# A change to a kernel

A Trainium2 kernel in raw Bass. Each change is traced through the code before it is run; then its result is given, and at the end why.

## The inputs

From the reference program:

~~~python
kernel_name = 'mk_xattn_ffn_d2_seqx_r8_cf6c20'
~~~

The reference program's inputs, by name, type and shape:

~~~text
x: float32 [2, 512, 128]
ctx_1024: float32 [2, 77, 128]
L0_xattn_Wqkv: float32 [384, 128]
L0_xattn_Wout: float32 [128, 128]
L0_xattn_b_out: float32 [128]
L0_xattn_Wgate: float32 [128, 128]
L0_xattn_b_gate: float32 [128]
L0_xattn_gamma: float32 [128]
L0_xattn_beta: float32 [128]
L0_ffn_Wg: float32 [128, 8]
L0_ffn_bg: float32 [8]
L0_ffn_W1: float32 [8, 128, 512]
L0_ffn_b1: float32 [8, 512]
L0_ffn_W2: float32 [8, 512, 128]
L0_ffn_b2: float32 [8, 128]
L1_xattn_W_Q: float32 [128, 128]
L1_xattn_b_Q: float32 [128]
L1_xattn_W_K: float32 [128, 128]
L1_xattn_b_K: float32 [128]
L1_xattn_W_V: float32 [128, 128]
L1_xattn_b_V: float32 [128]
L1_xattn_W_O: float32 [128, 128]
L1_xattn_b_O: float32 [128]
L1_ffn_router_w: float32 [8, 128]
L1_ffn_w1: float32 [8, 128, 512]
L1_ffn_w2: float32 [8, 512, 128]
~~~

## The kernel

This version passes the check below. Parts that the changes do not touch are left out, as marked.

~~~python
import numpy as np
import concourse.bass as bass
from concourse import mybir
from contextlib import ExitStack
B, T, D = 2, 512, 128
KV = 77
H, DH = 16, 8
P = 128
TILES = B * T // P
TB = T // P
KP = KV + 1
Q4 = 4
BN = 128
NEAR = P * BN // T + 2
LOW = 64
ST = 3 * H // Q4 * DH
GT = 2
GROUPS = TILES // GT
GQ = GT * P
UG = H // Q4
UNITS = UG * GROUPS
AHEAD = 2
# ... lines 23 to 25 left out
FC = FF // P
SLOT = 384
SC = SLOT // P
# ... lines 29 to 32 left out
NPAIR = B * T * K2
ROW = D + 1
CAP_D = int(1.25 * B * T * K2 / E) + 1
# ... lines 36 to 42 left out
C_COS, C_SIN, C_MASK = 0, T, 2 * T
# ... lines 44 to 47 left out
C_END = C_BCOL + TB * P
R_BOUT, R_BGATE, R_BO, R_BV, R_BG, R_B2 = 0, D, 2 * D, 3 * D, 4 * D, 4 * D + E
R_END = R_B2 + E * D
V_GAMMA, V_BETA, V_BOUT, V_BQ, V_BK, V_B1 = 0, 1, 2, 3, 4, 5
# ... lines 52 to 66 stand in the diff
               (0, "queries", 3), (1, "stack", 2), (2, "stack", 3)],
              [(-1, "tokens", 0), (-1, "queries", 0), (-1, "tokens", 1), (-1, "tokens", 2), (-1, "queries", 1),
               (-1, "stack", 0), (-1, "tokens", 3), (-1, "queries", 2), (-1, "stack", 1), (0, "queries", 3),
# ... lines 70 to 76 left out
DVE_QUERIES = [[(-1, "rotated", 0), (-1, "keys", 0), (-1, "rotated", 1), (-1, "stack", 0), (-1, "rotated", 2),
                (-1, "bias", 0), (-1, "stack", 1), (0, "rotated", 3), (1, "stack", 2), (1, "stack", 3),
                (3, "keys", 1)],
               [(-1, "sum", 0), (-1, "sum", 1), (-1, "norm", 0), (-1, "sum", 2), (-1, "norm", 1),
# ... lines 81 to 86 stand in the diff
def due(steps, u):
    for name, delay in steps.items():
        g, rest = divmod(u - delay - (UG - 1), UG)
# ... lines 90 to 92 left out
        elif rest == 0 and 0 <= g < GROUPS and not (g == GROUPS - 1 and name + "3" in steps):
            yield name, g
def bias_factors():
    pos = np.arange(BN, dtype=np.float64)
    dist = np.abs(pos[None, :] - pos[:, None])
    bias = np.exp(-dist * 0.1) - dist * 0.05
# ... lines 99 to 103 left out
    over_keys = bias @ weights(KV)
    over_tokens = weights(T)
    for t in range(TB):
        first = min(max(t * P * BN // T - 1, 0), BN - NEAR)
        yield over_keys[first:first + NEAR], over_tokens[first:first + NEAR, t * P:(t + 1) * P]
def constants():
# ... lines 110 to 112 left out
    freqs = np.arange(T, dtype=np.float32)[:, None] * inv_freq.astype(np.float32)[None, :]
    lane = np.arange(P) % DH
    angle = freqs[:, lane % half].T.astype(np.float32)
    c[:, C_COS:C_COS + T] = np.cos(angle.astype(np.float64))
    c[:, C_SIN:C_SIN + T] = np.where(lane[:, None] < half, -1.0, 1.0) * np.sin(angle.astype(np.float64))
    for t, (by_key, by_token) in enumerate(bias_factors()):
        for first in (0, LOW):
# ... lines 120 to 122 left out
    own = np.where(part < ST, part // DH % Q4, part - ST)
    c[:, C_MASK:C_MASK + Q4] = own == np.arange(Q4)[None, :]
    c[:, C_IOTA:C_IOTA + E] = np.arange(E)[None, :]
# ... lines 126 to 132 stand in the diff
    ACT = mybir.ActivationFunctionType
    AX = mybir.AxisListType
    with ExitStack() as stack:
        def sb(name, shape, dt=F32):
            return stack.enter_context(nc.sbuf_tensor(name, shape, dt))
        def sem(name):
            return stack.enter_context(nc.semaphore(name))
        sent = [nc.dram_tensor(f"sent{m}", (NSLOT, ROW), F32, kind="Internal").ap() for m in range(2)]
        back = [nc.dram_tensor(f"back{m}", (NPAIR, D), F32, kind="Internal").ap() for m in range(2)]
        cst = sb("cst", [P, C_END])
        sqw = sb("sqw", [P, len(W_NAMES), D])
        col = sb("col", [P, V_END])
        row = sb("row", [P, R_END])
# ... lines 146 to 160 left out
        norm = sb("norm", [P, TILES, D])
# ... lines 162 to 167 left out
        inT = sb("inT", [P, B, T])
# ... lines 169 to 171 left out
        qhi = sb("qhi", [P, 2, GQ], F32R)
        qlo = sb("qlo", [P, 2, GQ], F32R)
# ... lines 174 to 179 left out
        qst = sb("qst", [P, UG, B * T], F32R)
# ... lines 181 to 187 left out
        spare = sb("spare", [1, 4])
        one = sb("one", [1, P])
# ... lines 190 to 196 stand in the diff
        top = sb("top", [P, TILES, 8])
        topi = sb("topi", [P, TILES, 8], U32)
# ... lines 199 to 209 left out
        wtok = sb("wtok", [P, TILES, K2])
        xe = sb("xe", [P, E, SC, ROW])
# ... lines 212 to 217 stand in the diff
        raw = hT[:].rearrange("p a f s -> p (a f s)").rearrange("p (n e f) -> p n e f", e=PIECE, f=FF)
        most = sb("most", [P, 1])
        mostu = sb("mostu", [P, 1], U32)
        wover = sb("wover", [P, TILES, E])
        overh = hT[:].rearrange("p a f s -> p (a f s)")[:, 0:FC * T].rearrange("p (f t) -> p f t", f=FC)
        ps = stack.enter_context(nc.psum_tensor("ps", [P, 8, 512], F32))
        BS, BK, BNUM, BDEN, BY, BR = 0, 2, 4, 5, 6, 7
        STACK_BANKS = [BS, BK, BY, BNUM]
        def tokens_bank(g):
            return (BR, BNUM)[g % 2]
        def queries_bank(g):
            return (BY, BDEN)[g % 2]
        def weight(name):
            return sqw[:, W_NAMES.index(name), :]
# ... lines 232 to 234 left out
        s_cst = sem("constants_loaded")
        s_cstb = sem("bias_factors_loaded")
        s_h = sem("first_norm")
        s_rows = sem("row_loads")
# ... lines 239 to 264 left out
        s_qrep = sem("q_stacked")
        s_qstA = sem("q_stack_half_ACT")
        s_qstD = sem("q_stack_half_DVE")
# ... lines 268 to 277 left out
        s_bhigh = sem("bias_factors_high")
        s_bfac = sem("bias_factors")
# ... lines 280 to 289 stand in the diff
        s_base = sem("base_ready")
        s_pair = [sem(f"pair_numbers{m}") for m in range(2)]
# ... lines 292 to 294 left out
        s_log = [sem(f"logits{m}") for m in range(2)]
# ... lines 296 to 298 left out
        s_rank = [sem(f"ranks{m}") for m in range(2)]
        s_slot = [sem(f"slots{m}") for m in range(2)]
# ... lines 301 to 328 left out
        def overflows(eng):
            eng.wait_ge(s_most, 1)
            return eng.If(eng.value_load(mostu[0:1, 0:1], min_val=0, max_val=B * T) > SLOT)
        block = stack.enter_context(nc.Block())
        @block.sync
        def _(sp):
            xt = x.rearrange("b (t p) d -> p (b t) d", p=P)
            sp.dma_start(ctxs[:], ctx.rearrange("b k d -> k b d")).then_inc(s_ctx, 16)
            for b in range(B):
                sp.dma_start(xres[:, TB * b:TB * b + TB, :], xt[:, TB * b:TB * b + TB, :]).then_inc(s_x[b], 16)
            square = sq.rearrange("p (n d) -> p n d", d=D)
            sp.dma_start(sqw[:, 0:W_FIRST, :], square[:, 0:W_FIRST, :]).then_inc(s_sq, 16)
            sp.dma_start(sqw[:, W_FIRST:, :], square[:, W_FIRST:, :]).then_inc(s_rows, 16)
# ... lines 342 to 347 stand in the diff
                                 blank[:]).then_inc(s_blank[m], 16)
                for n in range(TILES):
                    sp.dma_start(back[m][n * GQ:(n + 1) * GQ, :].rearrange("(c p) d -> p c d", p=P),
                                 blank[:, 0:K2, 0:D]).then_inc(s_blank[m], 16)
            def first_weights(m, k):
                if k >= RAWS:
                    sp.wait_ge(s_w1lo[m], k - RAWS + 1)
                w = (w1b, w1d)[m].rearrange("p (n e f) -> p n e f", e=PIECE, f=FF)
                sp.dma_start(raw[:, k % RAWS], w[:, k]).then_inc(s_w1[k], 16)
            sp.wait_ge(s_set, 2)
# ... lines 358 to 360 left out
            sp.dma_start(w2[:], w2b.rearrange("p (e c d) -> p e c d", e=E, c=FC)).then_inc(s_w2[0], 16)
# ... lines 362 to 364 left out
            for m in range(2):
                sp.wait_ge(s_sent[m], 16 * NPAIR // P)
                for e in range(E):
                    if m == 1:
                        sp.wait_ge(s_pair[0], e + 1)
                        sp.wait_ge(s_xT[0], e + 1)
                    sp.dma_start(xe[:, e, :, :], sent[m][e * SLOT:(e + 1) * SLOT, :]
                                 .rearrange("(c p) d -> p c d", p=P)).then_inc(s_xe[e], 16)
                sp.wait_ge(s_back[m], 16 * E * SC)
                for g in range(GROUPS):
                    if m == 1:
                        sp.wait_ge(s_sum[0], GT * (g + 1))
                    sp.dma_start(got[:, GT * g:GT * g + GT, :, :],
                                 back[m][g * GQ * K2:(g + 1) * GQ * K2, :].rearrange("(t p k) d -> p t k d", p=P, k=K2))\
                      .then_inc(s_got[g], 16)
                if m == 0:
                    sp.wait_ge(s_down[0], E)
                    sp.wait_ge(s_sum[0], 1)
                    for k in range(RAWS):
                        first_weights(1, k)
                    sp.dma_start(w2[:], w2d.rearrange("p (e c d) -> p e c d", e=E, c=FC)).then_inc(s_w2[1], 16)
# ... lines 386 to 388 left out
            for g in range(GROUPS):
                sp.wait_ge(s_sum[1], GT * (g + 1))
                sp.dma_start(ot[:, GT * g:GT * g + GT, :], xres[:, GT * g:GT * g + GT, :]).then_inc(s_out, 16)
            sp.wait_ge(s_out, 16 * GROUPS)
        @block.gpsimd
        def _(pool):
# ... lines 395 to 400 left out
            pool.memset(one[:], 1.0).then_inc(s_iset, 1)
# ... lines 402 to 408 left out
            def link(ins):
                step[0] += 1
                ins.then_inc(s_pool, 1)
                pool.wait_ge(s_pool, step[0])
# ... lines 413 to 423 left out
            def send(m, g):
# ... lines 425 to 433 left out
            def residual(g):
                pool.wait_ge(s_hid[1], g + 1)
                pool.tensor_tensor(base[:, of_group(g), :], xres[:, of_group(g), :], hidk[:, of_group(g), 0, 0:D],
                                   ALU.add).then_inc(s_base, 1)
# ... lines 438 to 442 left out
            def route(m):
                for u in range(UNITS + max(POOL_STEPS[m].values())):
                    if u in WEIGHT_TURNS[m]:
                        low_weights(m, WEIGHT_TURNS[m].index(u))
                    for name, g in due(POOL_STEPS[m], u):
                        if name == "deviation":
                            deviations(of_group(g))
                        elif name == "residual":
                            if m == 1:
                                residual(g)
                        else:
                            send(m, g)
            def give_back(m):
                for e in range(E):
# ... lines 457 to 459 left out
                    pool.tensor_copy(pairu[:, e, :], xe[:, e, :, D]).then_inc(s_pair[m], 1)
# ... lines 461 to 468 left out
            def rotary_sum(g):
                pool.wait_ge(s_rope, g + 1)
                q = q32[:, g % 2, :]
                pool.tensor_tensor(q, q, ropeb[:, g % 2, :], ALU.add).then_inc(s_qsum, 1)
            def low_queries(g):
                pool.wait_ge(s_qhi, g + 1)
                if g >= 2:
                    pool.wait_ge(s_qrep, g - 1)
                pool.tensor_tensor(qlo[:, g % 2, :], q32[:, g % 2, :], qhi[:, g % 2, :].bitcast(F32), ALU.subtract)\
# ... lines 478 to 491 left out
            for b in range(B):
                deviations(of_batch(b))
# ... lines 494 to 500 stand in the diff
                pool.tensor_tensor(base[:, s, :], xres[:, s, :], hid[:, s, :], ALU.add).then_inc(s_hbase, 1)
                pool.tensor_tensor(hidb[:, s, :], hid[:, s, :],
                                   row[:, R_BOUT:R_BOUT + D].unsqueeze(1).broadcast_to([P, TB, D]),
                                   ALU.subtract).then_inc(s_hbase, 1)
            pool.tensor_copy(hidk[:, :, :, D], cst[:, C_PAIR:C_PAIR + TILES * K2].rearrange("p (t k) -> p t k", k=K2))\
# ... lines 506 to 515 left out
        def _(act):
            act.dma_start(col[:], cols).then_inc(s_cst, 16)
            act.dma_start(cst[:, 0:C_BROW], consts[:, 0:C_BROW]).then_inc(s_cst, 16)
            act.dma_start(cst[:, C_BROW:C_END], consts[:, C_BROW:C_END]).then_inc(s_cstb, 16)
            act.wait_ge(s_cst, 32)
            for b in range(B):
                own = cst[ST:ST + Q4, C_MASK:C_MASK + Q4].unsqueeze(1).unsqueeze(3).broadcast_to([Q4, UG, Q4, KP])
                act.activation(kst[ST:ST + Q4, b].rearrange("p (j q) k -> p j q k", j=UG), own, ACT.Identity)\
# ... lines 524 to 527 left out
            def load_table(func, n):
                act.activation(spare[0:1, n:n + 1], one[0:1, 0:1], func)
# ... lines 530 to 533 left out
            def attention(a, u):
                if u == 0:
                    maxima(a, 0)
                g, rest = divmod(u - AHEAD - 1, UG)
# ... lines 538 to 545 left out
                        act.wait_ge(s_pv[a], u - RING + 1)
                    act.activation(probT[0:KV, u % RING].rearrange("p (i q) t -> p i (q t)", i=2),
                                   ps[0:KV, BK:BK + 2, :], ACT.Exp).then_inc(s_exp[a], 1)
# ... lines 549 to 560 stand in the diff
                act.copy(hidk[:, s, 1, 0:D], hidk[:, s, 0, 0:D]).then_inc(s_hidk[m], 1)
            def turned(m, g):
                act.wait_ge(s_hTp[m], g + 1)
                b, at = divmod(g, GROUPS // B)
                act.copy(inT[:, b, GQ * at:GQ * at + GQ], ps[:, BR, 0:GQ]).then_inc(s_hTsb[m], 1)
# ... lines 566 to 572 stand in the diff
                    for f in range(FC):
                        n = FC * e + f
# ... lines 575 to 577 left out
                        bias = col[:, V_B1 + n:V_B1 + n + 1] if m == 0 else 0.0
                        act.activation(hT[:, e % 2, f, 0:CAP[m]], ps[:, 2 + n % 4, 0:CAP[m]], ACT.Silu,
                                       bias=bias).then_inc(s_silu[m], 1)
# ... lines 581 to 584 left out
            def attention_input(a, g):
# ... lines 586 to 588 left out
                if a == 0:
                    act.activation(dst, ps[:, tokens_bank(g), 0:GQ], ACT.Identity, scale=col[:, V_GAMMA:V_GAMMA + 1],
                                   bias=col[:, V_BETA:V_BETA + 1]).then_inc(s_inT, 1)
                else:
                    act.copy(dst, ps[:, tokens_bank(g), 0:GQ]).then_inc(s_inT, 1)
            def high_queries(a, g):
                if g >= 2:
                    act.wait_ge(s_qrep, GROUPS * a + g - 1)
                if a == 0:
                    act.wait_ge(s_qsum, g + 1)
                    act.copy(qhi[:, g % 2, :], q32[:, g % 2, :]).then_inc(s_qhi, 1)
                else:
                    act.wait_ge(s_q, GROUPS + g + 1)
                    act.activation(qhi[:, g % 2, :], ps[:, queries_bank(g), 0:GQ], ACT.Identity,
                                   bias=col[:, V_BQ:V_BQ + 1]).then_inc(s_qhi, 1)
            def stack_half(a, g):
                act.wait_ge(s_qrep, GROUPS * a + g + 1)
                act.copy(*stacked(g, 0)).then_inc(s_qstA, 1)
            def query_steps(a, turn):
                for name, g in at_turn(ACT_QUERIES[a], turn):
# ... lines 609 to 616 left out
            for a in range(2):
                query_steps(a, -1)
                load_table(ACT.Exp, 2 + a)
                for u in range(UNITS + max(ACT_STEPS[a].values())):
# ... lines 621 to 624 left out
                    for name, g in due(ACT_STEPS[a], u):
                        steps[name](a, g)
# ... lines 627 to 631 left out
                if a == 0:
                    with overflows(act):
                        for e in range(E):
                            for b in range(B):
                                n = B * e + b
                                for f in range(FC):
# ... lines 638 to 640 left out
                                    act.activation(overh[:, f, :], ps[:, f, :], ACT.Silu,
                                                   bias=col[:, V_B1 + FC * e + f:V_B1 + FC * e + f + 1])\
                                       .then_inc(s_osilu, 1)
        @block.vector
        def _(dve):
            order = {s_dve: 0, s_oorder: 0}
            def link(ins, on=s_dve):
                order[on] += 1
                ins.then_inc(on, 1)
                dve.wait_ge(on, order[on])
            def variances(src, n, at, parts=P):
                for k in range(n):
                    last = dve.bn_stats(stats[0:parts, at + k, :], src[:, k, :])
                link(last)
# ... lines 655 to 658 left out
            def normed(dst, src, n, at, parts=P):
                group[0] += 1
                dve.wait_ge(s_rstd, group[0])
                for k in range(n):
                    last = dve.tensor_scalar(dst[:, k, :], src[:, k, :], mv[0:parts, at + k, 0:1],
                                             rstd[0:parts, at + k:at + k + 1], ALU.subtract, ALU.mult)
# ... lines 665 to 670 left out
            def rows_of(g):
                return slice(GT * g, GT * g + GT)
            def attended(a, g):
                dve.wait_ge(s_nd[a], g + 1)
                b, at = divmod(g, GROUPS // B)
                link(dve.reciprocal(rden, numden[:, 1]))
                dve.tensor_tensor(attT[:, b, GQ * at:GQ * at + GQ], numden[:, 0], rden, ALU.mult)\
# ... lines 678 to 687 stand in the diff
                if a == 0:
                    dve.wait_ge(s_tanh, g + 1)
                    dve.wait_ge(s_yread, g + 1)
                    link(dve.scalar_tensor_tensor(out=ytok[:, s, :], in0=norm[:, s, :], scalar=1.0, in1=ytok[:, s, :],
                                                  op0=ALU.add, op1=ALU.mult))
                    link(dve.scalar_tensor_tensor(out=xres[:, s, :], in0=ytok[:, s, :], scalar=0.5, in1=base[:, s, :],
                                                  op0=ALU.mult, op1=ALU.add))
                else:
                    dve.wait_ge(s_yz, GROUPS + g + 1)
                    bo = row[:, R_BO:R_BO + D].unsqueeze(1).broadcast_to([P, GT, D])
                    dve.tensor_tensor(ytok[:, s, :], ps[:, BY, 0:GQ].rearrange("p (t d) -> p t d", t=GT), bo, ALU.add)\
                       .then_inc(s_yread, 1)
                    dve.wait_ge(s_yread, GROUPS + g + 1)
                    link(dve.tensor_tensor(xres[:, s, :], xres[:, s, :], ytok[:, s, :], ALU.add))
                variances(xres[:, s, :], GT, GT * g)
            def hidden(m, g):
                if m == 1 and g == 0:
                    dve.wait_ge(s_sent[0], 16 * NPAIR // P)
                normed(hidk[:, rows_of(g), 0, 0:D], xres[:, rows_of(g), :], GT, GT * g).then_inc(s_hid[m], 1)
            def choose(m, g):
                s = rows_of(g)
                dve.wait_ge(s_log[m], g + 1)
                lp = ps[:, BR, 0:GT * E].rearrange("p (t e) -> p t e", t=GT)
                if m == 0:
                    bg = gbias[:].unsqueeze(1).broadcast_to([P, GT, E])
                    link(dve.scalar_tensor_tensor(out=logit[:, s, :], in0=lp, scalar=GATE_DIV, in1=bg,
                                                  op0=ALU.mult, op1=ALU.add))
                else:
                    link(dve.tensor_copy(logit[:, s, :], lp))
                for t in range(GT * g, GT * g + GT):
                    last = dve.max(top[:, t, :], logit[:, t, :])
                link(last)
# ... lines 720 to 723 left out
                dve.tensor_tensor(wdif[:, s], top[:, s, 1], top[:, s, 0], ALU.subtract).then_inc(s_dif[m], 1)
                dve.wait_ge(s_dve, order[s_dve])
                link(dve.tensor_copy(topf[:, s, :], topi[:, s, 0:K2]))
                iota = cst[:, C_IOTA:C_IOTA + E].unsqueeze(1).unsqueeze(1).broadcast_to([P, GT, K2, E])
                link(dve.tensor_tensor(pick[:, s], topf[:, s, :].unsqueeze(3).broadcast_to([P, GT, K2, E]), iota,
                                       ALU.is_equal))
                dve.tensor_tensor(picked[:, s, :], pick[:, s, 0, :], pick[:, s, 1, :], ALU.add).then_inc(s_pick[m], 1)
            def slots(m, g):
                s = rows_of(g)
                dve.wait_ge(s_rank[m], g + 1)
                rp = ps[:, BR, P:P + GT * E].rearrange("p (t e) -> p t e", t=GT)
                link(dve.tensor_tensor(ranked[:, s], pick[:, s], rp.unsqueeze(2).broadcast_to([P, GT, K2, E]), ALU.mult))
                link(dve.tensor_reduce(rank[:, s, :], ranked[:, s], AX.X, ALU.add))
                dve.tensor_scalar(over[:, s, :], rank[:, s, :], float(CAP[m]), float(NSLOT), ALU.is_ge, ALU.mult)
                link(dve.scalar_tensor_tensor(out=slot[:, s, :], in0=topf[:, s, :], scalar=float(SLOT),
                                              in1=rank[:, s, :], op0=ALU.mult, op1=ALU.add))
                dve.tensor_tensor(slotu[:, s, :], slot[:, s, :], over[:, s, :], ALU.add).then_inc(s_slot[m], 1)
# ... lines 741 to 743 left out
            def keys_and_values(a):
# ... lines 745 to 758 left out
                dve.tensor_tensor(klo[:], kT[:], khi[:].bitcast(F32), ALU.subtract).then_inc(s_ksplit, 1)
# ... lines 760 to 777 left out
            def next_context(m, g):
# ... lines 779 to 781 left out
            def next_parts(m, g):
                if g == GROUPS - 1:
                    keys_and_values(1)
            def next_keys(m, g):
# ... lines 786 to 788 left out
            steps = dict(attended=attended, projected=projected, residual=residual, hidden=hidden,
                         choose=choose, slots=slots, next_context=next_context, next_parts=next_parts,
                         next_keys=next_keys)
# ... lines 792 to 799 left out
            def low_queries(g):
                dve.wait_ge(s_qhi, GROUPS + g + 1)
                if g >= 2:
                    dve.wait_ge(s_qrep, GROUPS + g - 1)
# ... lines 804 to 806 left out
            def stack_half(a, g):
                dve.wait_ge(s_qrep, GROUPS * a + g + 1)
                dve.tensor_copy(*stacked(g, 1)).then_inc(s_qstD, 1)
            def experts(m):
                def rows(e):
# ... lines 812 to 844 left out
            def combine(m, g):
# ... lines 846 to 854 left out
                for t in tiles:
                    dve.scalar_tensor_tensor(out=xres[:, t, :], in0=got[:, t, 1, :], scalar=wtok[:, t, 1:2],
                                             in1=norm[:, t, :], op0=ALU.mult, op1=ALU.add).then_inc(s_sum[m], 1)
            def before_attention(g):
                combine(0, g)
                dve.wait_ge(s_sum[0], GT * (g + 1))
                variances(xres[:, rows_of(g), :], GT, GT * g)
            def attention_norm(g):
                normed(norm[:, rows_of(g), :], xres[:, rows_of(g), :], GT, GT * g).then_inc(s_norm, 1)
            def bias_parts():
                dve.wait_ge(s_cstb, 16)
                by_key = cst[:, C_BROW:C_BROW + TB * KP].rearrange("p (t k) -> p t k", t=TB)
                dve.tensor_copy(btok[:], cst[:, C_BCOL:C_BCOL + TB * P].rearrange("p (t k) -> p t k", t=TB)).then_inc(s_bfac, 1)
                dve.tensor_copy(bkey[:], by_key).then_inc(s_bhigh, 1)
                dve.wait_ge(s_bhigh, 1)
                dve.tensor_tensor(bkey[LOW:P], by_key[LOW:P], bkey[LOW:P].bitcast(F32), ALU.subtract).then_inc(s_bfac, 1)
# ... lines 871 to 882 left out
            dve.wait_ge(s_cst, 32)
            dve.wait_ge(s_ctxT, 1)
            dve.tensor_scalar(kinT[:], ps[:, 0, 0:B * KV].rearrange("p (b k) -> p b k", b=B),
                              col[:, V_GAMMA:V_GAMMA + 1], col[:, V_BETA:V_BETA + 1], ALU.mult, ALU.add)\
               .then_inc(s_kin, 1)
            for b in range(B):
                s = slice(TB * b, TB * b + TB)
                normed(norm[:, s, :], hid[:, s, :], TB, TB * b).then_inc(s_norm, 1)
                if b == 0:
                    keys_and_values(0)
            def query_steps(a, turn):
                for name, g in at_turn(DVE_QUERIES[a], turn):
                    if name == "sum":
                        before_attention(g)
                    elif name == "norm":
# ... lines 898 to 904 left out
                    elif name == "keys":
                        stack_keys(0, g)
# ... lines 907 to 916 stand in the diff
            experts(0)
            with overflows(dve):
                link(dve.tensor_tensor(ranked[:], pick[:], over[:].unsqueeze(3).broadcast_to([P, TILES, K2, E]),
                                       ALU.mult), s_oorder)
                link(dve.tensor_tensor(ranked[:], ranked[:], wtok[:].unsqueeze(3).broadcast_to([P, TILES, K2, E]),
                                       ALU.mult), s_oorder)
                link(dve.tensor_tensor(wover[:], ranked[:, :, 0, :], ranked[:, :, 1, :], ALU.add), s_oorder)
                link(dve.tensor_scalar(wover[:], wover[:], 1.0 / NSLOT, None, ALU.mult), s_oorder)
                for e in range(E):
                    b2 = row[:, R_B2 + e * D:R_B2 + (e + 1) * D].unsqueeze(1).broadcast_to([P, TB, D])
                    for b in range(B):
                        dve.wait_ge(s_odown, B * e + b + 1)
                        y = ytok[:, 0:TB, :]
                        dve.tensor_tensor(y, ps[:, 4, :].rearrange("p (t d) -> p t d", t=TB), b2, ALU.add)\
                           .then_inc(s_osum, 1)
                        dve.wait_ge(s_osum, B * e + b + 1)
                        for k in range(TB):
                            t = TB * b + k
                            last = dve.scalar_tensor_tensor(out=xres[:, t, :], in0=y[:, k, :], scalar=wover[:, t, e:e + 1],
                                                            in1=xres[:, t, :], op0=ALU.mult, op1=ALU.add)
                        link(last, s_oorder)
            query_steps(1, -1)
            for u in range(UNITS + max(DVE_STEPS[1].values())):
                attention(1, u)
                query_steps(1, u)
                for name, g in due(DVE_STEPS[1], u):
                    steps[name](1, g)
# ... lines 944 to 947 left out
        def _(pe):
            def warm_up(n, bank=BR):
# ... lines 950 to 956 left out
            def scores(a, u):
                b, at, j = place(u)
                if j == 0:
                    pe.wait_ge(s_qstA, GROUPS * a + u // UG + 1)
                    pe.wait_ge(s_qstD, GROUPS * a + u // UG + 1)
# ... lines 962 to 976 left out
            def shifted_scores(a, u):
                b, at, j = place(u)
                pe.wait_ge(s_pkTsb[a], u + 1)
                if u == 0:
                    pe.wait_ge(s_qstA, GROUPS * a + 2)
                    pe.wait_ge(s_qstD, GROUPS * a + 2)
# ... lines 983 to 986 left out
                for q in range(Q4):
# ... lines 988 to 990 left out
                    for i in range(GT if a == 0 else 0):
                        t = (at // P + i) % TB
                        o = GQ * (q % 2) + i * P
                        last = pe.matmul(ps[0:KP, BK + q // 2, o:o + P], bkey[0:LOW + NEAR, t, :],
                                         btok[0:LOW + NEAR, t, :], start=False, stop=(i == GT - 1))
                last.then_inc(s_st[a], 1)
            def attend(a, u):
                b, at, j = place(u)
                pe.wait_ge(s_exp[a], u + 1)
                if u == 0:
                    pe.wait_ge(s_qstA, GROUPS * (a + 1))
                    pe.wait_ge(s_qstD, GROUPS * (a + 1))
# ... lines 1003 to 1009 left out
                                         start=(j == 0), stop=(j == UG - 1))
                last.then_inc(s_pv[a], 1)
# ... lines 1012 to 1035 stand in the diff
                    pe.wait_ge(s_slot[m], g)
                if m == 1 and g == 0:
                    pe.wait_ge(s_inT, 2 * GROUPS)
                transposed(BR, lambda k: hidk[:, GT * g + k, 0, 0:D], GT).then_inc(s_hTp[m], 1)
            def logits(m, g):
                pe.wait_ge(s_hTsb[m], g + 1)
                b, at = divmod(g, GROUPS // B)
                for k in range(GT):
                    q0 = GQ * at + k * P
                    last = pe.matmul(ps[:, BR, k * E:(k + 1) * E], inT[:, b, q0:q0 + P], router[:, m, :],
                                     start=True, stop=True)
                last.then_inc(s_log[m], 1)
            def ranks(m, g):
                pe.wait_ge(s_pick[m], g + 1)
                for k in range(GT):
                    t = GT * g + k
                    for s in range(t + 1):
                        last = pe.matmul(ps[:, BR, P + k * E:P + (k + 1) * E], tri[:] if s == t else ones[:],
                                         picked[:, s, :], start=(s == 0), stop=(s == t))
                if m == 0 and g == GROUPS - 1:
                    for t in range(TILES):
                        last = pe.matmul(ps[:, BR, 2 * P:2 * P + E], ones[:], picked[:, t, :],
                                         start=(t == 0), stop=(t == TILES - 1))
                last.then_inc(s_rank[m], 1)
            def project_kv(a):
                pe.wait_ge(s_kin, a + 1)
                names = (("k0", 0), ("k0p", 256)) if a == 0 else (("k1", 0),)
                for name, at in names:
                    pe.matmul(ps[:, 2, at:at + B * KV], weight(name), kinT[:].rearrange("p b k -> p (b k)"),
                              start=True, stop=True)
                for b in range(B):
                    last = pe.matmul(ps[0:KV, 3, b * D:(b + 1) * D], kinT[:, b, :], weight(f"v{a}"),
# ... lines 1068 to 1078 left out
            def next_context(m, g):
# ... lines 1080 to 1082 left out
            def next_parts(m, g):
                if g == GROUPS - 1:
                    pe.wait_ge(s_exp[0], UNITS)
                    project_kv(1)
            def next_keys(m, g):
# ... lines 1088 to 1095 stand in the diff
                    pe.wait_ge(s_kvfree, 1)
                for j in range(UG):
                    for i, part in enumerate((qhi, qlo)):
                        last = pe.matmul(ps[0:ST, STACK_BANKS[g] + j // 2, GQ * (j % 2):GQ * (j % 2) + GQ], sel[:, i, j, :],
                                         part[:, g % 2, :], start=(i == 0), stop=(i == 1))
                last.then_inc(s_qrep, 1)
            def tokens_in(a, g):
# ... lines 1103 to 1107 left out
                transposed(tokens_bank(g), lambda k: norm[:, GT * g + k, :], GT).then_inc(s_inTp, 1)
            def project_q(a, g):
# ... lines 1110 to 1114 left out
                last = pe.matmul(ps[:, queries_bank(g), 0:GQ], weight(f"q{a}"), q, start=True, stop=True)
                if a == 0:
                    last = pe.matmul(ps[:, queries_bank(g), GQ:2 * GQ], weight("q0p"), q, start=True, stop=True)
                last.then_inc(s_q, 1)
            def query_steps(a, turn):
                for name, g in at_turn(PE_QUERIES[a], turn):
# ... lines 1121 to 1128 left out
            def attention(a):
                query_steps(a, -1)
                scores(a, 0)
                query_steps(a, 0)
                maxima(a, 0)
# ... lines 1134 to 1139 stand in the diff
                    if u + 1 < UNITS:
                        maxima(a, u + 1)
                    if u + 2 < UNITS:
                        scores(a, u + 2)
                    if AHEAD <= u < UNITS + AHEAD:
                        attend(a, u - AHEAD)
                    if u >= UNITS + AHEAD:
                        warm_up(WARM_TAIL[a], 1)
                    for name, g in due(PE_STEPS[a], u):
                        steps[name](a, g)
            def experts(m):
# ... lines 1151 to 1157 left out
                def rows_in(e):
# ... lines 1159 to 1161 left out
                    for c in range(SC):
                        n = chunk_rows(EVEN[m], c)
                        last = pe.matmul(ps[:, e % 2, c * P:c * P + n], xe[0:n, e, c, 0:D], ident[0:n, 0:n],
# ... lines 1165 to 1201 left out
            pe.wait_ge(s_sq, 16)
            project_kv(0)
# ... lines 1204 to 1210 stand in the diff
            with overflows(pe):
                for e in range(E):
# ... lines 1213 to 1237 left out
def kernel(x, ctx_1024, L0_xattn_Wqkv, L0_xattn_Wout, L0_xattn_b_out, L0_xattn_Wgate, L0_xattn_b_gate,
           L0_xattn_gamma, L0_xattn_beta, L0_ffn_Wg, L0_ffn_bg, L0_ffn_W1, L0_ffn_b1, L0_ffn_W2, L0_ffn_b2,
           L1_xattn_W_Q, L1_xattn_b_Q, L1_xattn_W_K, L1_xattn_b_K, L1_xattn_W_V, L1_xattn_b_V,
           L1_xattn_W_O, L1_xattn_b_O, L1_ffn_router_w, L1_ffn_w1, L1_ffn_w2):
# ... lines 1242 to 1245 left out
    wq, wk, wv = wqkv[:D].T, wqkv[D:2 * D].T, wqkv[2 * D:].T
    square = [grouped(wq), grouped(partner(wq)), grouped(wk), grouped(partner(wk)), wv, a["L0_xattn_Wout"].T, a["L0_xattn_Wgate"].T,
              grouped(a["L1_xattn_W_Q"]), grouped(a["L1_xattn_W_K"]), a["L1_xattn_W_V"], a["L1_xattn_W_O"]]
    b1 = a["L0_ffn_b1"].reshape(E * FC, P).T
    cols = [a["L0_xattn_gamma"][:, None], a["L0_xattn_beta"][:, None], a["L0_xattn_b_out"][:, None],
            grouped(a["L1_xattn_b_Q"][None, :]).T, grouped(a["L1_xattn_b_K"][None, :]).T, b1]
    rows = [a["L0_xattn_b_out"], a["L0_xattn_b_gate"], a["L1_xattn_b_O"], a["L1_xattn_b_V"], a["L0_ffn_bg"],
# ... lines 1253 to 1255 left out
    def down(w):
        return w.reshape(E, FC, P, D).transpose(2, 0, 1, 3).reshape(P, E * FC * D)
# ... lines 1258 to 1264 stand in the diff
    arrays = {k: np.ascontiguousarray(v) for k, v in arrays.items()}
    nc = bacc.Bacc("TRN2", target_bir_lowering=False, num_devices=1)
    args = [nc.dram_tensor(k, v.shape, mybir.dt.from_np(v.dtype), kind="ExternalInput").ap() for k, v in arrays.items()]
    out = nc.dram_tensor("out", (B, T, D), mybir.dt.float32, kind="ExternalOutput").ap()
    two_block_kernel(nc, *args, out)
    r = run_bass_kernel_spmd(nc, [arrays], core_ids=[0])
    return r.results[0]["out"]
~~~

## The check

Each version is built for the chip and then run in the instruction-level simulator with its race detector on. The run must end, and the outputs must be finite and agree with the reference within bounds. A version can fail by a data race, a semaphore race, a deadlock, NaN or inf, wrong values, a read of memory that it has not written, or a refusal by the build. The simulator fills memory that was never written with NaN and refuses most reads of bytes that still belong to an earlier tile.

## Change 1, to the kernel above

~~~diff
--- before.py
+++ after.py
@@ -52,15 +52,15 @@
 V_END = V_B1 + E * FC
 W_FIRST = 5
 W_NAMES = ["q0", "q0p", "k0", "k0p", "v0", "out0", "gate0", "q1", "k1", "v1", "o1"]
-PE_STEPS = [dict(gate3=5, project=4, gate=7, turn=9, logits=10, ranks=11, next_context=8, next_parts=10,
-                 next_keys=11, turn3=7, logits3=9, ranks3=10),
+PE_STEPS = [dict(project=4, turn=8, logits=9, ranks=10, next_context=8, next_parts=10, next_keys=11,
+                 turn3=6, logits3=8, ranks3=9),
             dict(project=4, turn=7, logits=7, ranks=9)]
-DVE_STEPS = [dict(attended=5, projected3=6, residual3=7, hidden3=9, projected=8, residual=9, hidden=10,
-                  choose=12, slots=13, next_context=11, next_parts=13, next_keys=14, choose3=11, slots3=12),
+DVE_STEPS = [dict(attended=5, projected3=6, residual3=6, hidden3=8, projected=7, residual=7, hidden=9,
+                  choose=11, slots=12, next_context=12, next_parts=13, next_keys=14, choose3=10, slots3=11),
              dict(attended=5, residual=7, hidden=8, choose=10, slots=11)]
-ACT_STEPS = [dict(projected3=4, tanh3=5, projected=5, tanh=7, copies=8, turned=9),
+ACT_STEPS = [dict(tanh3=4, tanh=5, copies=8, turned=8),
              dict(copies=9, turned=7)]
-POOL_STEPS = [dict(deviation=10, residual=12, send=15),
+POOL_STEPS = [dict(deviation=9, residual=12, send=14),
               dict(deviation=5, residual=7, send=10)]
 PE_QUERIES = [[(-1, "tokens", 0), (-1, "queries", 0), (-1, "keys", 0), (-1, "tokens", 1), (-1, "tokens", 2),
                (-1, "queries", 1), (-1, "stack", 0), (-1, "queries", 2), (-1, "tokens", 3), (-1, "stack", 1),
@@ -81,6 +81,7 @@
                 (-1, "sum", 3), (-1, "norm", 2), (-1, "norm", 3), (-1, "low", 0), (-1, "low", 1),
                 (-1, "stack", 0), (-1, "low", 2), (-1, "stack", 1), (0, "low", 3), (1, "stack", 2),
                 (2, "stack", 3)]]
+GATE_TURN = 4
 WEIGHT_TURNS = [[6, 7, 8, 9], [3, 4, 5, 6]]
 def at_turn(queries, turn):
     return [(name, g) for when, name, g in queries if when == turn]
@@ -126,7 +127,7 @@
     token = np.arange(TILES)[None, :, None] * P + np.arange(P)[:, None, None]
     c[:, C_PAIR:C_PAIR + TILES * K2] = (token * K2 + np.arange(K2)).reshape(P, TILES * K2)
     return c
-def two_block_kernel(nc, x, ctx, consts, sq, cols, rows, wg, wr, w1b, w2b, w1d, w2d, out):
+def two_block_kernel(nc, x, ctx, consts, sq, cols, rows, wg, wr, wo, w1b, w2b, w1d, w2d, out):
     F32, BF16, U32 = mybir.dt.float32, mybir.dt.bfloat16, mybir.dt.uint32
     F32R = mybir.dt.float32r
     ALU = mybir.AluOpType
@@ -190,7 +191,6 @@
         attT = sb("attT", [P, B, T])
         numden = cst[:, 0:2 * GQ].rearrange("p (i t) -> p i t", i=2)
         rden = cst[:, 2 * GQ:3 * GQ]
-        yT = cst[:, 3 * GQ:4 * GQ]
         ytok = hidb
         gbias = sb("gbias", [P, E])
         logit = sb("logit", [P, TILES, E])
@@ -212,6 +212,10 @@
         xhi = sb("xhi", [P, 2, SLOT], F32R)
         xlo = sb("xlo", [P, 2, SLOT], F32R)
         hT = sb("hT", [P, 2, FC, SLOT])
+        outer = attT[:, 1, P:2 * P]
+        gatef = xe[0:1, 0, 0, 0:D]
+        gater = qhi[0:LOW + 1, 0, :]
+        gateo = qlo[0:LOW + 1, 0, 0:D]
         ye = probT[:].rearrange("p g h q -> p (g h q)")[:, 0:E * SC * D].rearrange("p (e c d) -> p e c d", e=E, c=SC)
         got = xe[:].rearrange("p e c d -> p (e c d)")[:, 0:TILES * K2 * D]\
             .rearrange("p (t k d) -> p t k d", t=TILES, k=K2)
@@ -280,10 +284,10 @@
         s_pv = [sem(f"attended{m}") for m in range(2)]
         s_nd = [sem(f"attended_in_sbuf{m}") for m in range(2)]
         s_att = [sem(f"attT_ready{m}") for m in range(2)]
-        s_yT = sem("yT_in_sbuf")
+        s_gatep = sem("gate_weights_projected")
+        s_gate = sem("gate_weights_folded")
         s_yz = sem("y_projected")
         s_yread = sem("y_read")
-        s_z = sem("gate_projected")
         s_tanh = sem("gate_tanh")
         s_hbase = sem("residual_ready")
         s_hidk = [sem(f"moe_rows{m}") for m in range(2)]
@@ -342,6 +346,7 @@
             sp.dma_start(row[:], rows.broadcast_to([P, R_END])).then_inc(s_rows, 16)
             sp.dma_start(router[:, 0, :], wg).then_inc(s_rows, 16)
             sp.dma_start(router[:, 1, :], wr).then_inc(s_rows, 16)
+            sp.dma_start(outer, wo).then_inc(s_rows, 16)
             def blanks(m):
                 for e in range(E):
                     sp.dma_start(sent[m][e * SLOT:(e + 1) * SLOT, :].rearrange("(c p) d -> p c d", p=P),
@@ -494,7 +499,7 @@
             for g in range(GROUPS):
                 rotary_sum(g)
                 low_queries(g)
-            pool.wait_ge(s_rows, 64)
+            pool.wait_ge(s_rows, 80)
             pool.wait_ge(s_cst, 32)
             for b in range(B):
                 s = of_batch(b)
@@ -549,12 +554,9 @@
                 if u + 1 < UNITS:
                     maxima(a, u + 1)
             def tanh(a, g):
-                act.wait_ge(s_z, g + 1)
-                act.activation(norm[:, GT * g:GT * g + GT, :], ps[:, BY, 0:GQ].rearrange("p (t d) -> p t d", t=GT),
+                act.wait_ge(s_yz, g + 1)
+                act.activation(norm[:, GT * g:GT * g + GT, :], ps[:, BY, :].rearrange("p (t n d) -> p t n d", t=GT, n=2)[:, :, 1],
                                ACT.Tanh, scale=0.5).then_inc(s_tanh, 1)
-            def projected(a, g):
-                act.wait_ge(s_yz, g + 1)
-                act.activation(yT, ps[:, BY, 0:GQ], ACT.Identity, bias=col[:, V_BOUT:V_BOUT + 1]).then_inc(s_yT, 1)
             def copies(m, g):
                 act.wait_ge(s_hid[m], g + 1)
                 s = slice(GT * g, GT * g + GT)
@@ -566,7 +568,7 @@
             def weights(m):
                 act.wait_ge(s_dif[m], GROUPS)
                 act.activation(wexp[:], wdif[:], ACT.Exp).then_inc(s_wexp[m], 1)
-            steps = dict(projected=projected, tanh=tanh, copies=copies, turned=turned)
+            steps = dict(tanh=tanh, copies=copies, turned=turned)
             def experts(m):
                 act.wait_ge(s_w1lo[m], PIECES)
                 for e in range(E):
@@ -678,10 +680,9 @@
                    .then_inc(s_att[a], 1)
             def projected(a, g):
                 dve.wait_ge(s_yz, g + 1)
-                dve.wait_ge(s_yT, g + 1)
                 if g == 0:
                     dve.wait_ge(s_hbase, 2 * B)
-                dve.tensor_tensor(ytok[:, rows_of(g), :], ps[:, BY, GQ:2 * GQ].rearrange("p (t d) -> p t d", t=GT),
+                dve.tensor_tensor(ytok[:, rows_of(g), :], ps[:, BY, :].rearrange("p (t n d) -> p t n d", t=GT, n=2)[:, :, 0],
                                   hidb[:, rows_of(g), :], ALU.subtract).then_inc(s_yread, 1)
             def residual(a, g):
                 s = rows_of(g)
@@ -907,10 +908,23 @@
                     else:
                         bias_parts()
             query_steps(0, -1)
-            dve.wait_ge(s_rows, 64)
+            dve.wait_ge(s_rows, 80)
             link(dve.tensor_scalar(gbias[:], row[:, R_BG:R_BG + E], GATE_DIV, None, ALU.mult))
+            def gate_weights():
+                dve.wait_ge(s_gatep, 1)
+                dve.wait_ge(s_qrep, 3)
+                dve.wait_ge(s_rows, 80)
+                dve.memset(gateo.bitcast(F32), 1.0)
+                link(dve.memset(gater.bitcast(F32), 0.0))
+                dve.tensor_copy(weight("gate0"), ps[:, BR, 0:D])
+                link(dve.tensor_tensor(gatef, ps[0:1, BR, D:2 * D], row[0:1, R_BGATE:R_BGATE + D], ALU.add))
+                link(dve.tensor_copy(gater[0:1, D:2 * D], gatef))
+                dve.tensor_tensor(gater[LOW:LOW + 1, D:2 * D], gatef, gater[0:1, D:2 * D].bitcast(F32), ALU.subtract)\
+                   .then_inc(s_gate, 1)
             for u in range(UNITS + max(DVE_STEPS[0].values())):
                 attention(0, u)
+                if u == GATE_TURN + AHEAD:
+                    gate_weights()
                 query_steps(0, u)
                 for name, g in due(DVE_STEPS[0], u):
                     steps[name](0, g)
@@ -1012,24 +1026,23 @@
             def project(a, g):
                 pe.wait_ge(s_att[a], g + 1)
                 if g >= 1:
-                    pe.wait_ge(s_tanh if a == 0 else s_yread, g if a == 0 else GROUPS + g)
+                    pe.wait_ge(s_yread, GROUPS * a + g)
+                    if a == 0:
+                        pe.wait_ge(s_tanh, g)
+                if a == 0 and g == 0:
+                    pe.wait_ge(s_gate, 1)
                 b, at = divmod(g, GROUPS // B)
                 q0 = GQ * at
-                if a == 0:
-                    pe.matmul(ps[:, BY, 0:GQ], weight("out0"), attT[:, b, q0:q0 + GQ], start=True, stop=True)
+                both = sqw[:, W_NAMES.index("out0"):W_NAMES.index("gate0") + 1, :].rearrange("p n d -> p (n d)")
                 for k in range(GT):
-                    o = (GQ if a == 0 else 0) + k * D
-                    last = pe.matmul(ps[:, BY, o:o + D], attT[:, b, q0 + k * P:q0 + (k + 1) * P],
-                                     weight("out0" if a == 0 else "o1"), start=True, stop=True)
+                    tile = attT[:, b, q0 + k * P:q0 + (k + 1) * P]
+                    if a == 0:
+                        o = ps[:, BY, k * GQ:(k + 1) * GQ]
+                        pe.matmul(o, gateo, gater, start=True, stop=False)
+                        last = pe.matmul(o, tile, both, start=False, stop=True)
+                    else:
+                        last = pe.matmul(ps[:, BY, k * D:(k + 1) * D], tile, weight("o1"), start=True, stop=True)
                 last.then_inc(s_yz, 1)
-            def gate(a, g):
-                pe.wait_ge(s_yT, g + 1)
-                pe.wait_ge(s_yread, g + 1)
-                for k in range(GT):
-                    z = ps[:, BY, k * D:(k + 1) * D]
-                    pe.matmul(z, one[:], row[0:1, R_BGATE:R_BGATE + D], start=True, stop=False)
-                    last = pe.matmul(z, yT[:, k * P:(k + 1) * P], weight("gate0"), start=False, stop=True)
-                last.then_inc(s_z, 1)
             def turn(m, g):
                 pe.wait_ge(s_hid[m], g + 1)
                 if g >= 1:
@@ -1088,8 +1101,16 @@
                 if g == GROUPS - 1:
                     pe.wait_ge(s_nd[0], GROUPS)
                     stack_k(1)
-            steps = dict(project=project, gate=gate, turn=turn, logits=logits, ranks=ranks, next_context=next_context,
+            steps = dict(project=project, turn=turn, logits=logits, ranks=ranks, next_context=next_context,
                          next_parts=next_parts, next_keys=next_keys)
+            def gate_weights():
+                pe.wait_ge(s_rows, 80)
+                pe.wait_ge(s_cst, 16)
+                pe.wait_ge(s_qstA, 3)
+                pe.wait_ge(s_qstD, 3)
+                pe.matmul(ps[:, BR, 0:D], outer, weight("gate0"), start=True, stop=True)
+                pe.matmul(ps[0:1, BR, D:2 * D], col[:, V_BOUT:V_BOUT + 1], weight("gate0"), start=True, stop=True)\
+                  .then_inc(s_gatep, 1)
             def stack_q(a, g):
                 pe.wait_ge(s_qlo, GROUPS * a + g + 1)
                 if a == 0 and g == 1:
@@ -1134,6 +1155,8 @@
                 scores(a, 1)
                 query_steps(a, 1)
                 for u in range(UNITS + max(PE_STEPS[a].values())):
+                    if a == 0 and u == GATE_TURN:
+                        gate_weights()
                     if u < UNITS:
                         shifted_scores(a, u)
                     query_steps(a, u + 2)
@@ -1204,7 +1227,7 @@
             pe.wait_ge(s_set, 11)
             pe.wait_ge(s_kones, B)
             pe.wait_ge(s_iset, 8)
-            pe.wait_ge(s_rows, 64)
+            pe.wait_ge(s_rows, 80)
             attention(0)
             experts(0)
             pe.wait_ge(s_ye[0], E)
@@ -1258,7 +1281,7 @@
     arrays = {
         "x": a["x"], "ctx": a["ctx_1024"], "consts": constants(), "square": np.concatenate(square, axis=1),
         "cols": np.concatenate(cols, axis=1), "rows": np.concatenate(rows)[None, :],
-        "wg": a["L0_ffn_Wg"], "wr": a["L1_ffn_router_w"].T,
+        "wg": a["L0_ffn_Wg"], "wr": a["L1_ffn_router_w"].T, "wo": a["L0_xattn_Wout"],
         "w1b": up(a["L0_ffn_W1"]), "w2b": down(a["L0_ffn_W2"]),
         "w1d": up(a["L1_ffn_w1"]), "w2d": down(a["L1_ffn_w2"]),
     }
~~~

### Trace

1. The hunks in order.
 - Step tables: `gate`, the ACT `projected` and the `gate3`/`projected3` entries go; delays shrink.
 - `GATE_TURN = 4`. New argument `wo`. `yT` is removed from `cst`.
 - New views: `outer = attT[:, 1, 128:256]`, `gatef = xe[0:1,0,0,0:128]`, `gater = qhi[0:65, 0, :]`, `gateo = qlo[0:65, 0, 0:128]`.
 - `s_yT` and `s_z` become `s_gatep` and `s_gate`.
 - Sync adds a fifth `s_rows` DMA; waits go from 64 to 80.
 - ACT tanh reads half of each BY tile; DVE `projected` reads the other half.
 - DVE and PE each gain `gate_weights`; PE `project` writes all 512 columns of BY.

2. Constants: T=512, B=2, TILES=8, GT=2, GROUPS=4, GQ=256, UG=4, UNITS=16, AHEAD=2. `s_rows` gets sqw second part, row, two routers and wo: 5×16 = 80. The waits in Pool, DVE and PE all read 80. The full count is needed for all five to have landed, and no printed wait keeps 64.

3. Algebra. Old z = (Wout·att + b_out)·Wg + b_gate. New weight is `outer.T @ gate0`. `outer` holds raw `L0_xattn_Wout`, while `out0` is its transpose. matmul(out, lhsT, rhs) = lhsT.T@rhs, so the result is Wout.T @ Wgate.T, which is out0 @ gate0. Bias: col b_out.T @ gate0 = [1,128], plus b_gate row. Both agree with the old value.

4. y half: old `projected` read att·out0 without b_out and subtracted `hidb = hid - b_out`. New gater columns 0:128 are zero, so the y half still lacks b_out. Index: "p (t n d)", t=2, n=2, d=128; tile k writes k·256..k·256+255, n=0 is y and n=1 is z. The widths match `both`, 256 columns, provided out0 and gate0 are adjacent: indices 5 and 6. They are.

5. Bias matmul: `gateo` [65,128] ones, `gater` [65,256]. Row 0 holds the float32r-rounded bias and row 64 the remainder; the other rows are zero. Row 64 starts at partition 64, a legal quadrant start. The DVE write `gater[64:65]` reads `gatef` at partition 0 and `gater[0:1]` at partition 0: both inputs start in one quadrant, output in another. That is legal and resembles `bkey[LOW:P]` only partly; output at partition 64 from inputs at 0 is a partition shift. The Trainium skill page on VectorE compares the start quadrants of input and output with those of earlier instructions to say held or not; it does not call an output in another quadrant than the inputs illegal. Each is one partition wide.

6. Types: the gateo/gater operands are F32R for both; `tile` and `both` are F32. Does one accumulation group with float32r first and fp32 second hold? `shifted_scores` already puts float32r `bkey/btok` with start=False on earlier partial sums, so a group is several instructions; PSUM accumulates fp32 whatever the input. The memset goes through `.bitcast(F32)`: could the build demand that F32R matmul operands be written as rounded float32r? 1.0 and 0.0 are exact. Whether the builder verifies the producer's dtype is not printed; passing code writes `bkey`, `qhi`, `khi` as F32R outputs, while `s_set` memsets are left out. The `kst` ones and zeros fill is printed: an `act.activation` into the F32R `kst`.

7. Two groups in BY: tile 0 with start=True clears the bank's bits in all quadrants; its second matmul accumulates; then tile 1's start clears again, after tile 0's group is finished. The groups do not interleave, and data stays. Same for BR: [128] then [1,128] at 128:256, each one matmul.

8. Life of qhi/qlo slot 0. Group 2 uses slot 0 (g%2) and group 3 slot 1. DVE `gate_weights` waits `s_qrep >= 3`, so stack_q of g=2 has read slot 0. Next writer of slot 0 is attention 1, g=0: `high_queries(1,0)` has no `s_qrep` wait but waits `s_q >= GROUPS+1`. That needs the PE's projection of queries for block 1, which PE issues after attention(0), experts(0). `s_q` increments on PE completion, in program order after every `project`. Closed. For qlo slot 0, DVE waits `s_qhi >= 5`, which follows that.
 Does anyone else write slot 0 before gate_weights? low_queries(2) on Pool precedes qrep 3. Other readers of qhi slot 0: Pool low_queries(2) read qhi before `s_qlo`, before qrep. Closed.

9. Does PE reach qrep 3 without the gate? Within PE, `gate_weights` at u=4 comes before `query_steps(a, 6)`. DVE_QUERIES[0] has stack 2 at turn 1 and PE waits `s_qstA, 3` and `s_qstD, 3`; ACT's turn is hidden, but scores of group 2 (u=8) is issued at u=6 and needs `s_qstA >= 3` anyway. So at u=4 the wait is two units earlier. PE stack 2 must come no later than turn 5 (`query_steps` at u=3). DVE waits for stack 2 in its turn 1 loop, which precedes DVE units 2 and 3. With PE issuing stack 2 later than turn 5, DVE would stop at its turn 1 while PE needs attention units; `attend` at PE u=3 is unit 1 and needs DVE work of about unit 1 to 3. Block 0's entry "(0, "queries", 3), (1, "stack", 2), (2, "stack", 3)" places PE stack 2 at turn 1. Then PE's wait closes provided ACT's stack half is early, as it must be near there.

10. BR use at turn 4: BR is tokens_bank(0), (2), and STACK_BANKS = BS, BK, BY, BNUM, so stack never uses BR. tokens of group 2 were read by ACT (`s_inT`) before queries 2, hence before qstA 3. Warm_up uses BR by default on PE itself, and a warm_up between gate_weights and the DVE read would spoil it. In the attention loop warm_up appears at u >= 18. Next BR writer is `turn3`/`turn` at: turn g=0 delay 8, u=8+3=11; it waits `s_hid >= 1`, which DVE issues after its gate_weights (u=6). Closed. Hidden lines of tokens 3 use BNUM.

11. DVE reads of BR against other engines: at that time ACT does not read BR until `turned`. PE attend uses BNUM, BDEN. Closed. PE write to BR precedes `s_gatep`; the increment sits only on the second matmul, and PE completes in order.

12. `weight("gate0")` is overwritten by DVE after both PE reads, by `s_gatep`. No other reader before `project`; PE waits `s_gate` at g=0. Its increment is on the last DVE op; earlier ones: memset gateo is unlinked, gate0 copy is unlinked. Linked ops after them complete in strict FIFO order on DVE; the page gives ScalarE/VectorE queues as strict FIFO, and the passing `link(last)` after loops relies on it. `gatef` and `gater[0:1]` reads each follow a link. The zero memset is linked before row writes. Closed.

13. `outer` in attT[:,1,128:256]: next written by attended g=2, DVE `attended` delay 5: u=5+3+8=16, after DVE's wait on `s_gatep` at u=6. Batch 1 columns 128:256 belong to g=2. Closed. `gatef` in xe: are there earlier writers of xe? The first printed write is the sync load after `s_sent[0]`, reached only after `residual`, later than gate use. `blank` may alias xe elsewhere; the definition of `blank` is left out. If `blank` were xe, gatef would race with the blank DMAs' reads; this does not show in the printed lines.

14. BY order: project g=1 waits `s_yread >= 1` and `s_tanh >= 1`, covering both readers. First project (u=7) against STACK_BANKS BY for group 2 and queries_bank: read before qst halves, waited at `s_qstA >= 3`. ACT and DVE both read BY, though: tanh waits `s_yz, g+1`, DVE `projected` waits `s_yz, g+1`, with no wait between them. The removed `dve.wait_ge(s_yT, g + 1)` was the line that kept ACT's read before DVE's, and the old `gate` waited `s_yread` before tanh's data appeared.

15. Does anything else order them? ACT: tanh(g) at delay 5, u=8 for g=0, waits only `s_yz >= 1`. DVE: `projected` delay 7, u=10. DVE may be two units later, because its attention(0,9) and (0,10) come between. Those depend on PE maxima, whose chain runs with ACT: but `s_tanh` is waited by DVE only in `residual`, after `projected`. Is ACT's tanh(0) complete by then? ACT issues tanh at its u=8, before its unit-9 work; DVE's attention at u=9,10 needs ACT results of a later unit only if the hidden lines so wait. ACT's `exp` at its u=9 follows tanh(0) in its FIFO, and PE attend(7) at u=9 follows exp 8. DVE's attention body is hidden. For `tanh3` at 4 and `projected3` at 6, the same gap of two units occurs at u=19 and 21, beyond UNITS=16+AHEAD=18, where no attention work remains on either engine. So for g=3: ACT waits `s_yz >= 4`, DVE waits `s_yz >= 4`, and both can then read BY at once.

16. Check g=3 for an intervening wait on DVE. Before `projected(3)` at u=21: attended(3) is at u=20 under delay 5, which increments `s_att` that PE needs for yz 4. So DVE's wait in projected(3) follows with at most `hidden` of an earlier group between: hidden(2) at u=20; choose(2) comes only at u=22. Nothing between waits `s_tanh, 4`. Both reads start on the same increment of `s_yz`, in bank 6, all four quadrants. The PSUM page states that two different engines on one bank × quadrant collide, ScalarE-read with VectorE-read included, on disjoint columns too. In the check this counts as a bank conflict only if its detector treats read-read as one; two reads are not a data race by bytes.

17. Weighing. The algebra, lifetimes and counts close. The unordered pair ACT `ps[:, BY]` read in tanh and DVE `ps[:, BY]` read in projected remains; the old code kept a wait precisely between its two BY readers. The open point is whether the simulator's detector reports two reads. Against a pass stand this and the hidden `blank` alias; the likeliest failure is a bank conflict, on the tail group where both wait for `s_yz >= 4`.

Verdict before the run: it fails with a data race (chance of passing: 42 in 100).

### Result

The version failed with a data race.

~~~text
PsumBankConflict: PSUM bank conflict (core 0): DVE READ(ps) and the earlier Activation READ(ps) both use PSUM bank 6, partitions 0-31, and nothing orders them: the earlier instruction is Activation instruction #43 and engine DVE is only synchronized with Activation instructions through #38.
Prior Instruction I-727 : ACT Activation wait:S[y_projected]>=1 out=[dt.float32@norm_set:[[1024, 128], [1, 256]]] in=[dt.float32@ps_set+3200:[[4096, 128], [256, 2], [1, 128]], 0, 0.5, 0] func=ActivationFunctionType.Tanh  update:S[gate_tanh]++1
Current Instruction I-1445 : DVE TensorTensor wait:S[residual_ready]>=4 out=[dt.float32@hidb_set:[[1024, 128], [1, 256]]] in=[dt.float32@ps_set+3072:[[4096, 128], [256, 2], [1, 128]], dt.float32@hidb_set:[[1024, 128], [1, 256]]] op=AluOpType.subtract  update:S[y_read]++1
~~~

## Trying a fix

Steps 14 and 15 found it: I-727 is ACT's `tanh` on `s_yz` 1, I-1445 is DVE's `projected(0, 0)` after `s_hbase` 4, both reading `BY`, bank 6. The conflict is already at group 0. A repair can order DVE after `s_tanh`; ACT runs `tanh` earlier.

~~~diff
--- before.py
+++ after.py
@@ -681,4 +681,5 @@
             def projected(a, g):
                 dve.wait_ge(s_yz, g + 1)
+                dve.wait_ge(s_tanh, g + 1)
                 if g == 0:
                     dve.wait_ge(s_hbase, 2 * B)
~~~

The wait puts each DVE read of `BY` after the ACT read, and `project` already waits for both. ACT runs `tanh` at turns 8, 12, 16 and 19, DVE `projected` at 10, 14, 18 and 21, and `tanh3` precedes `copies` in its turn, so no cycle appears. Counts and space stay. The left-out `blank` and later turns, not reached by the stopped run, could still hide a fault; a pass is likelier. Chance of passing: 83 in 100.

The patched version passed the check.

The run confirms that `dve.wait_ge(s_tanh, g + 1)` cures the conflict; the patched version was not run on a chip. It gives up the overlap of the two reads of `BY`. In block 0 the new wait also implies the `s_yz` wait kept above it and the `s_tanh` wait in `residual`, so both are now redundant. The forecast's doubt about `blank` rested on left-out lines, and the pass reports no fault there.

## Why change 1 failed

The rule comes from the Trainium skill's PSUM page: two engines may not use one bank × quadrant unordered, even when both only read and their columns are disjoint.

Before the change, `dve.wait_ge(s_yT, g + 1)` put DVE behind ACT's read of `BY`, and `gate` waited for `s_yread` before it produced what `tanh` read.

A chip is exposed too: the same page measured such collisions between a ScalarE read and a VectorE read, giving status 1004 and mostly wrong data when the streams overlap. Whether they overlap in this kernel was not run.

The trace in hindsight. The verdict was right. Step 14 decided it.
Step 17, "on the tail group": the run stopped at group 0 already. Step 15's argument from the gap of two units left that group open on left-out attention lines, and they did not order the pair.
Step 10, "so stack never uses BR": `STACK_BANKS[g] + j // 2` gives 6 and 7 for g=2, and 7 is `BR`. The `s_qstA, 3` and `s_qstD, 3` waits protect it.
Step 9, "the wait is two units earlier": `attend` of unit 0, at u=2, already waits for 4 on both. So turn 5, the `query_steps` call at u=3, is already too late for PE's stack 2.
Step 1, "delays shrink": DVE `next_context` rises from 11 to 12.
Steps 6, 11 and 13 leaned on left-out lines. The build accepted step 6's operands. The `gatef` placement doubted in step 13 stands in the patched version, which passed.

To carry over. When a change lets ScalarE and VectorE access the same quadrant of one PSUM bank, even on separate columns and even only to read, check that one waits for the other's completion, not merely for the matmul both consume.
